# A change to a kernel

A Trainium2 kernel in Tile. Each change is traced through the code before it is run; then its result is given, and at the end why.

## The inputs

From the reference program:

~~~python
kernel_name = 'mk_prb_d2_jaxref_r4_7aa8d6'
~~~

The reference program's inputs, by name, type and shape:

~~~text
L0_attn_x: float32 [2, 2048, 256]
L0_attn_w_qkv: float32 [256, 768]
L0_attn_w_out: float32 [256, 256]
L0_ffn_w1: float32 [1024, 256]
L0_ffn_b1: float32 [1024]
L0_ffn_w2: float32 [256, 1024]
L0_ffn_b2: float32 [256]
L1_attn_time_mix_k: float32 [256]
L1_attn_time_mix_v: float32 [256]
L1_attn_time_mix_r: float32 [256]
L1_attn_W_k: float32 [256, 256]
L1_attn_W_v: float32 [256, 256]
L1_attn_W_r: float32 [256, 256]
L1_attn_W_o: float32 [256, 256]
L1_attn_time_decay: float32 [256]
L1_attn_time_first: float32 [256]
L1_ffn_router: float32 [256, 8]
L1_ffn_experts_gate: float32 [8, 256, 128]
L1_ffn_experts_up: float32 [8, 256, 128]
L1_ffn_experts_down: float32 [8, 128, 256]
L1_ffn_shared_gate: float32 [256, 256]
L1_ffn_shared_up: float32 [256, 256]
L1_ffn_shared_down: float32 [256, 256]
~~~

## The kernel

This version passes the check below. Parts that the changes do not touch are left out, as marked.

~~~python
from collections import deque
from contextlib import ExitStack, nullcontext
import numpy as np
import concourse.bass as bass
import concourse.tile as tile
from concourse import bass_isa, mybir
from concourse._compat import with_exitstack
from concourse.masks import make_identity
F32 = mybir.dt.float32
F32R = mybir.dt.float32r
F16 = mybir.dt.float16
I32 = mybir.dt.int32
# ... lines 13 to 15 left out
AX = mybir.AxisListType
PSUM = bass.MemoryType.PSUM
DRAM = bass.MemoryType.DRAM
B, T, C = 2, 2048, 256
NH, HD = 16, 16
HID = 1024
NE = 8
ED = 128
P = 128
CH = 512
NT = CH // P
NCHUNK = B * T // CH
CT = 256
N2 = CT // P
CPB = T // CH
VW = NH * 17 + 15
# ... lines 32 to 42 stand in the diff
SPQ = mybir.EngineType.SP
INPUTS = [
    "L0_attn_x", "L0_attn_w_qkv", "L0_attn_w_out", "L0_ffn_w1", "L0_ffn_b1", "L0_ffn_w2", "L0_ffn_b2",
# ... lines 46 to 50 left out
class Layer:
    def __init__(self, tc, io, out, ctx):
        self.tc, self.nc, self.io, self.out, self.ctx = tc, tc.nc, io, out, ctx
        self.V, self.S, self.G, self.PE = tc.nc.vector, tc.nc.scalar, tc.nc.gpsimd, tc.nc.tensor
        pool = lambda n, b, **k: ctx.enter_context(tc.tile_pool(name=n, bufs=b, **k))
# ... lines 56 to 66 stand in the diff
    def setup(self):
        V, G, c, dr = self.V, self.G, self.const, self.dr
        self.id32 = c("id32", [P, P])
        make_identity(self.nc, self.id32)
        self.mhalf = c("mhalf", [P, NT])
        G.memset(self.mhalf, -0.5)
        self.iota = c("iota", [P, NE])
        G.iota(self.iota, pattern=[[1, NE]], base=0, channel_multiplier=0, allow_small_or_imprecise_dtypes=True)
        self.iot = c("iot", [P, 40])
        G.iota(self.iot, pattern=[[1, 40]], base=0, channel_multiplier=0, allow_small_or_imprecise_dtypes=True)
# ... lines 77 to 81 left out
        self.xd = [dr.tile([CH, 2 * C], F16, name=f"xd{k}") for k in range(NCHUNK)]
        self.rd = [dr.tile([CH, C], F32, name=f"rd{k}") for k in range(NCHUNK)]
        self.x1d = [dr.tile([CH, C], F32, name=f"x1d{k}") for k in range(NCHUNK)]
        self.x2d = [dr.tile([CH, C], F32, name=f"x2d{k}") for k in range(NCHUNK)]
        self.cap = [CH * (b - a) for a, b in GROUPS]
        self.ntl = [-(-((2 * n + NE * (P - 1)) // P) // 2) * 2 for n in self.cap]
# ... lines 88 to 93 left out
        V = self.V
# ... lines 95 to 100 left out
        V = self.V
# ... lines 102 to 115 left out
    def split(self, hi, lo, src, s, eng=None):
        if eng is self.S:
            self.S.activation(hi, src, AF.Copy, scale=s)
        elif eng is self.G:
            self.G.tensor_scalar(hi, src, s, 1.0, ALU.mult, ALU.mult)
        else:
            self.V.tensor_scalar(hi, src, s, None, ALU.mult)
        self.V.scalar_tensor_tensor(lo, src, s, hi, ALU.mult, ALU.subtract)
    def weights_a(self, st, p0):
        nc, V, S, G, PE, io, c = self.nc, self.V, self.S, self.G, self.PE, self.io, self.const
# ... lines 126 to 143 left out
        for cc in range(2):
# ... lines 145 to 149 left out
        V.tensor_reduce(self.al1, w1, AX.X, ALU.add, apply_absolute_value=True)
        V.tensor_scalar(self.al1, self.al1, 1.0 / C, None, ALU.mult)
        al2 = c("al2", [P, 2])
        V.tensor_reduce(al2, w2, AX.X, ALU.add, apply_absolute_value=True)
# ... lines 154 to 166 left out
        self.sh = self.mulc(2.0**14, rh)
# ... lines 168 to 172 left out
        self.e0, self.r0 = self.pow2(self.amr[:, 2:3])
# ... lines 174 to 179 left out
    def weights_b(self, st):
        nc, V, S, G, PE, io, c = self.nc, self.V, self.S, self.G, self.PE, self.io, self.const
        wo = st.tile([P, 2, C], F32, name="wo")
# ... lines 183 to 196 left out
        gu = st.tile([P, NE + 2, 2, 2 * ED], F32, name="gu")
# ... lines 198 to 222 left out
        e1, r1 = self.pow2(m(3))
        self.wo = c("wo", [P, 2, 2, C], F16)
        self.split(self.wo[:, 0], self.wo[:, 1], wo, self.mulc(2.0**11, r1), S)
        self.so = self.mulc(2.0**6, self.r0)
        self.ou = self.mulc(2.0**-17, self.e0, e1)
# ... lines 228 to 237 left out
        self.gts = self.mulc(2.0**-12, e3)
        e4, r4 = self.pow2(m(8))
        ws4 = self.mulc(2.0**11, r4)
        self.fu = self.mulc(2.0**-8, e3, e3, e4)
# ... lines 242 to 259 left out
        self.gu = c("guw", [P, NE + 2, 2, 2, 2 * ED], F16)
# ... lines 261 to 265 left out
    def layernorm(self, x, xn, name):
        V, G, wk = self.V, self.G, self.sm
# ... lines 268 to 281 left out
    def mm3(self, out, lh, ll, rh, rl, start, stop, **k):
        n = len(lh)
        seq = [(lh[i], rh[i]) for i in range(n)] + [(ll[i], rh[i]) for i in range(n)] + [(lh[i], rl[i]) for i in range(n)]
        for i, (a, b) in enumerate(seq):
            self.PE.matmul(out, a, b, start=start and i == 0, stop=stop and i == len(seq) - 1, **k)
    def prepare(self, c, xp):
        nc, V, G = self.nc, self.V, self.G
        x = xp.tile([P, NT, C], F32, tag="x", name=f"x{c}", bufs=3)
        nc.sync.dma_start(x, self.io["L0_attn_x"].flatten_outer_dims()[c * CH : (c + 1) * CH].rearrange("(t p) d -> p t d", p=P))
        xn = xp.tile([P, NT, C], F32, tag="xn", name=f"xn{c}", bufs=1)
        self.layernorm(x, xn, f"a{c}")
        xhl = xp.tile([P, NT, 2 * C], F16, tag="xhl", name=f"xhl{c}")
        self.halves(xhl, xn)
        xT = xp.tile([P, 4, CH], F16, tag="xT", name=f"xT{c}")
# ... lines 296 to 301 left out
    def ffn_in(self, c, u, xp):
        S, PE = self.S, self.PE
        _, xT, h = self.s0[c]
        if u % 2 == 0:
            self.psh = self.psS.tile([P, 2, CH], F32, tag="s", name=f"psh{c}_{u}")
        ps = self.psh[:, u % 2]
        for k in range(4):
            PE.matmul(ps, self.s1T[:, k % 2, u * P : (u + 1) * P], xT[:, k], start=k == 0, stop=k == 3)
        hf = xp.tile([P, CH], F32, tag="hf", name=f"hf{c}_{u}", bufs=3)
        S.activation(hf, ps, AF.Gelu, bias=self.b1[:, u : u + 1], scale=self.al1[:, u : u + 1])
        self.split(h[:, u, 0], h[:, u, 1], hf, self.sh, self.G)
    def ffn_out(self, c, t, xp):
        V, G, PE = self.V, self.G, self.PE
        x, _, h = self.s0[c]
        ps = self.mtile(f"psr{c}_{t}")[:, 0:C]
        for u in range(8):
            for hl in range(2):
                PE.matmul(ps, h[:, u, hl, t * P : (t + 1) * P], self.s2T[:, u], start=u == 0 and hl == 0, stop=u == 7 and hl == 1)
# ... lines 320 to 322 left out
        self.nc.sync.dma_start(self.rd[c][t * P : (t + 1) * P], r)
    def stageA(self, c):
        nc, V, S, G, PE, wk = self.nc, self.V, self.S, self.G, self.PE, self.wk
        i = c % CPB
        ex = self.exact
# ... lines 328 to 340 stand in the diff
                load(t + 1)
            xT = xTs[t]
            kT = self.kv.tile([P, 4 * npk, P], SD, tag="kT", name=f"kT{nm}")
# ... lines 344 to 347 left out
            lh = [xT[:, cc] for cc in range(2)]
            ll = [xT[:, 2 + cc] for cc in range(2)]
            w = lambda hl, a, b: [self.wq[:, hl, cc, a:b] for cc in range(2)]
# ... lines 351 to 377 stand in the diff
                dup = lambda x: x.unsqueeze(2).to_broadcast([P, NH, 2, 16])
                V.tensor_copy(ks[:, :, 0:64].rearrange("p h (r e) -> p h r e", r=2)[:, :, :, 0:16], dup(rk))
# ... lines 380 to 386 stand in the diff
                    V.tensor_tensor(kr, kr, self.krun, ALU.max)
                self.krun = kr
                bd = self.sm.tile([P, NH], F32, tag="bd", name=f"bd{nm}")
                V.tensor_tensor(bd, n2[:, 0:NH], kr, ALU.add)
                V.tensor_tensor(self.bmax, self.bmax, bd, ALU.max)
# ... lines 392 to 398 stand in the diff
    def exact_rows(self, c, t, rq, rk, qT, kT, kTs):
        V, S, PE, wk = self.V, self.S, self.PE, self.wk
        nm = f"{c}_{t}"
        st = self.qk.bitcast(F32)
        qs, ks = st[:, 0], st[:, 1]
        V.tensor_scalar(qs[:, :, 0:16], rq, 0.25, None, ALU.mult)
        V.memset(qs[:, :, 16:17], 0.0)
        V.tensor_copy(ks[:, :, 0:16], rk)
        def turn(src, dsts, w):
            ps = self.mtile(f"psx{nm}_{w}")
            for g in range(4):
                PE.transpose(ps[:, g * P : (g + 1) * P], src[:, 4 * g : 4 * g + 4, :].rearrange("p a b -> p (a b)"), self.id32)
            for g, dst in enumerate(dsts):
                V.tensor_copy(dst, ps[:, g * P : (g + 1) * P])
        q = [x[:, 0, t * P : (t + 1) * P] for x in qT]
        turn(qs, q, 0)
        turn(ks, [kT[:, g] for g in range(4)], 1)
        tiles = [x for cc in range(c - c % CPB, c) for x in self.kTs[cc]] + kTs + [kT]
        m = self.sm.tile([P, NH, CPB + 1], F32, tag="xm", name=f"xm{nm}")
        V.memset(m, NEG)
        for h in range(NH):
            g, r = h // 4, slice(32 * (h % 4), 32 * (h % 4) + 32)
            past = tiles[:-1]
            for n in range(0, len(past), 4):
                ps = self.mtile(f"psm{nm}_{h}_{n}")
                k = min(4, len(past) - n)
                for j in range(k):
                    PE.matmul(ps[:, j * P : (j + 1) * P], q[g][r], past[n + j][r, g, :], start=True, stop=True)
# ... lines 427 to 433 stand in the diff
        V.tensor_scalar(qs[:, :, 16:17], qs[:, :, 16:17], -1.0, None, ALU.mult)
        turn(qs, q, 2)
    def slot(self, b, nh):
        return b if nh == 2 else b % 2 * 2 + b // 2
    def scores(self, blk, g, j, a):
        V, S, G, PE, wk = self.V, self.S, self.G, self.PE, self.wk
        c, t0, nq = blk
        c0, f0 = c - c % CPB, (c % CPB) * NT + t0
        kT = self.kTs[c0 + j // NT][j % NT]
        q0, qw, nh = max(0, j - f0) * P, nq * P, 2 * NT // nq
        s = self.psS.tile([P, nh, qw], F32, tag="s", name=f"s{c}_{t0}_{g}_{j}_{a}")
        for b in range(nh):
            h = nh * a + b
            r, n, m = (slice(32 * h, 32 * h + 32), g, 0) if self.exact else (slice(64 * (h % 2), 64 * (h % 2) + 64), 2 * g + h // 2, h // 2)
            PE.matmul(s[:, self.slot(b, nh), q0:], kT[r, n, :], self.qTs[c][g][r, m, t0 * P + q0 : t0 * P + qw], start=True, stop=True)
        if self.exact and j >= f0:
            sd = s[:, :, q0 : q0 + P]
            V.tensor_tensor(sd, sd, self.maskT.unsqueeze(1).to_broadcast([P, nh, P]), ALU.add)
        p = wk.tile([P, nh, qw], F32, tag="p", name=f"p{c}_{t0}_{g}_{j}_{a}", bufs=3)
        S.activation(p[:, :, q0:], s[:, :, q0:], AF.Exp)
        if j >= f0:
            pd = p[:, :, q0 : q0 + P]
            V.tensor_tensor(pd, pd, self.causal.unsqueeze(1).to_broadcast([P, nh, P]), ALU.mult)
        return p
    def weigh(self, blk, g, j, a, p):
        V, PE, wk = self.V, self.PE, self.wk
        c, t0, nq = blk
        c0, f0 = c - c % CPB, (c % CPB) * NT + t0
        nk, q0, qw, nh = f0 + nq, max(0, j - f0) * P, nq * P, 2 * NT // nq
        v = self.vs[c0 + j // NT][j % NT]
        if j == 0 and a == 0:
            self.pv = self.psPV.tile([P, CH], F32, tag="pv", name=f"pv{c}_{t0}_{g}")
            if g == 0:
                self.o = wk.tile([P, nq, C], F32, tag="o", name=f"o{c}_{t0}", bufs=1)
        pv, o = self.pv, self.o
        for b in range(nh):
# ... lines 470 to 479 stand in the diff
        p4 = ps[:, 0:qw].rearrange("p (t h e) -> p t h e", t=nq, e=32)
        rc = self.sm.tile([P, nq, 4], F32, tag="rc", name=f"rc{c}_{t0}_{g}")
        V.tensor_scalar(rc, p4[:, :, :, 16], 1e-30, None, ALU.max)
        V.reciprocal(rc, rc)
        for t in range(nq):
            V.tensor_tensor(
# ... lines 486 to 515 stand in the diff
        nm = f"{c}_{hf}"
        grp = next((k for k, (a, b) in enumerate(GROUPS) if a <= c < b), None)
        n0 = 0 if grp is None else (c - GROUPS[grp][0]) * NT + hf * N2
        t2 = lambda tag, shape=(P, 2, CT), dt=F32, bufs=1: wk.tile(list(shape), dt, tag=tag, name=f"{tag}{nm}", bufs=bufs)
        small = lambda n, sh, dt=F32: self.sm.tile(sh, dt, tag=n, name=f"{n}{nm}")
        rows = slice(hf * CT, (hf + 1) * CT)
        if (c, hf) in self.x1:
            x1 = self.x1[c, hf]
        else:
            x1 = t2("x1", (P, N2, C))
            nc.sync.dma_start(x1, self.x1d[c][rows].rearrange("(t p) d -> p t d", p=P))
        if n0 == 0:
            V.memset(self.cnt, 0.0)
# ... lines 529 to 550 stand in the diff
                PE.matmul(psr[:, t * NE : (t + 1) * NE], x32[:, cc, 1 + t * P : 1 + (t + 1) * P], self.rt[:, cc], start=cc == 0, stop=cc == 1)
        lg = psr[:, 0 : N2 * NE].rearrange("p (t e) -> p t e", e=NE)
        mx, pb, sm = small("rmx", [P, N2]), small("rpb", [P, N2, NE]), small("rsm", [P, N2])
        V.tensor_reduce(mx, lg, AX.X, ALU.max)
        bc = lambda x, n=NE: x.unsqueeze(2).to_broadcast([P, N2, n])
        V.tensor_tensor(pb, lg, bc(mx), ALU.subtract)
        S.activation(pb, pb, AF.Exp)
# ... lines 558 to 564 stand in the diff
            V.max_index(i8[:, t], m8[:, t], pb[:, t])
        tl = slice(n0, n0 + N2)
# ... lines 567 to 569 left out
        V.tensor_copy(cf, m8[:, :, 0:2])
        oh = small("roh", [P, N2 * 2, NE])
        ef = ei.rearrange("p t k -> p (t k)").unsqueeze(2).to_broadcast([P, N2 * 2, NE])
        V.tensor_tensor(oh, self.iota.unsqueeze(1).to_broadcast([P, N2 * 2, NE]), ef, ALU.is_equal)
# ... lines 574 to 633 stand in the diff
            V.scalar_tensor_tensor(d2[:, eh], po[:, eh], w_ap, kS[:, eh], ALU.add, ALU.subtract)
# ... lines 635 to 647 stand in the diff
        S.activation(d1, d1, AF.Exp, scale=-1.0)
# ... lines 649 to 692 stand in the diff
        p4 = ps.rearrange("p (t k n) -> p t k n", t=2, k=2)
# ... lines 694 to 700 stand in the diff
            V.tensor_tensor(th, th, p4[:, :, 1], ALU.mult)
        else:
            for t in range(2):
                V.scalar_tensor_tensor(th[:, t], th[:, t], coef[t], p4[:, t, 1], ALU.mult, ALU.mult)
        return th
# ... lines 706 to 709 left out
        return x.rearrange("p e a b c -> p (e a) b c") if len(x.shape) == 5 else x.rearrange("p e a b -> p (e a) b")
    def expert_turn(self, nm, th):
# ... lines 712 to 718 stand in the diff
        ps = self.mtile(f"psy{nm}")
        for t in range(2):
            tok = slice(t * P, (t + 1) * P)
            w = lambda hl: [self.expert(self.dn, ids[t])[:, hl]]
            self.mm3(ps[:, t * C : (t + 1) * C], [hT[:, 0, tok]], [hT[:, 1, tok]], w(0), w(1), True, True)
        return ps
    def dispatch(self, grp, nm, n0, oa, o4, xhl):
        V, G, PE = self.V, self.G, self.PE
        cap, SR = self.cap[grp], self.cap[grp] + P
        tl = slice(n0, n0 + N2)
        ei, rk = self.ei[:, tl], self.rk[:, tl]
        small = lambda n, sh, dt=F32: self.sm.tile(sh, dt, tag=n, name=f"{n}{nm}")
        ps = self.mtile(f"psrk{nm}")
        for m, mat in enumerate((self.below, self.ones)):
            PE.matmul(ps[:, m * N2 * NE : (m + 1) * N2 * NE], mat, oa.rearrange("p t e -> p (t e)"), start=True, stop=True)
        rr = small("rrr", [P, N2, NE])
        for t in range(N2):
            V.tensor_tensor(rr[:, t], ps[:, t * NE : (t + 1) * NE], self.cnt, ALU.add)
            V.tensor_tensor(self.cnt, self.cnt, ps[:, (N2 + t) * NE : (N2 + t + 1) * NE], ALU.add)
        for t in range(N2):
            V.tensor_tensor(o4[:, t], o4[:, t], rr[:, t].unsqueeze(1).to_broadcast([P, 2, NE]), ALU.mult)
        V.tensor_reduce(rk.rearrange("p t k -> p (t k)"), o4.rearrange("p t k e -> p (t k) e"), AX.X, ALU.add)
        V.tensor_scalar(rk, rk, float(cap - 1), None, ALU.min)
        po = small("rpo", [P, N2 * 2], I32)
        V.scalar_tensor_tensor(po, ei.rearrange("p t k -> p (t k)"), float(SR), rk.rearrange("p t k -> p (t k)"), ALU.mult, ALU.add)
        for t in range(N2):
            for k in range(2):
                G.indirect_dma_start(self.xsd[grp], bass.IndirectOffsetOnAxis(ap=po[:, 2 * t + k : 2 * t + k + 1], axis=0), xhl[:, t], None)
    def stageE(self, grp):
        nc, V, S, G, PE, wk = self.nc, self.V, self.S, self.G, self.PE, self.wk
        cap, SR, ntl = self.cap[grp], self.cap[grp] + P, self.ntl[grp]
        nt = cap // P
        one = lambda n, sh, dt=F32: self.cp.tile(sh, dt, tag=n, name=f"{n}{grp}{self.exact}")
# ... lines 752 to 757 left out
        V.tensor_tensor_scan(ic, self.ones1.to_broadcast([P, NE]), te, 0.0, ALU.mult, ALU.add)
        V.tensor_tensor(ex, ic, te, ALU.subtract)
        it = self.iot[:, 0:ntl].unsqueeze(2).to_broadcast([P, ntl, NE])
        b8 = lambda x: x.unsqueeze(1).to_broadcast([P, ntl, NE])
        ge, lt = (wk.tile([P, 40, NE], F32, tag="ys", name=f"{k}{grp}", bufs=2)[:, 0:ntl] for k in ("ege", "elt"))
# ... lines 763 to 769 stand in the diff
        V.tensor_reduce(ff[:, 0:ntl], lt, AX.X, ALU.add)
        V.tensor_copy(fi[:, 0:ntl], ff[:, 0:ntl])
        V.tensor_tensor(lt, it, b8(ex), ALU.subtract)
        V.tensor_scalar(te, self.iota, float(SR), None, ALU.mult)
        V.scalar_tensor_tensor(lt.rearrange("p a b -> p (a b)"), lt.rearrange("p a b -> p (a b)"), float(P), ge.rearrange("p a b -> p (a b)"), ALU.mult, ALU.mult)
        V.tensor_tensor(ge, ge, b8(te), ALU.mult)
        V.tensor_tensor(lt, lt, ge, ALU.add)
# ... lines 777 to 783 stand in the diff
        V.tensor_scalar(ex, ex, float(P), None, ALU.mult)
        pi = one(f"epi{grp}", [P, nt * 2], I32)
        ei = self.ei[:, 0:nt].rearrange("p t k -> p (t k)")
        for k in range(0, nt * 2, 8):
            V.tensor_tensor(lt[:, 0:8], b8(self.iota)[:, 0:8], ei[:, k : k + 8].unsqueeze(2).to_broadcast([P, 8, NE]), ALU.is_equal)
            V.tensor_tensor(lt[:, 0:8], lt[:, 0:8], b8(ex)[:, 0:8], ALU.mult)
            V.tensor_reduce(of[:, k : k + 8], lt[:, 0:8], AX.X, ALU.add)
# ... lines 791 to 797 stand in the diff
                n = min(8, ntl - i)
                _, self.off = nc.values_load_multi_w_load_instructions(oi[0:1, i : i + n], engines=[SPQ], min_val=0, max_val=NE * SR - P)
            xs[i] = wk.tile([P, 4, P], F16, tag="xe", name=f"xe{grp}_{i}", bufs=4)
# ... lines 801 to 809 stand in the diff
                    _, self.eid = nc.values_load_multi_w_load_instructions(fi[0:1, i : i + n], engines=[PEQ], min_val=0, max_val=NE - 1)
# ... lines 811 to 829 stand in the diff
            nc.sync.dma_start(x2, self.x2d[c][r : r + P])
            ys = []
            for k in range(2):
# ... lines 833 to 843 stand in the diff
        self.s0 = {}
        with tc.tile_pool(name="p0", bufs=1) as p0, tc.tile_pool(name="xp", bufs=2) as xp:
            with tc.tile_pool(name="wsta", bufs=1) as st:
                self.weights_a(st, p0)
                self.prepare(0, xp)
            with tc.tile_pool(name="wstb", bufs=1) as st:
                wb = self.weights_b(st)
                self.prepare(1, xp)
                z = st.tile([P, 2 * C], F16, name="z")
                V.memset(z, 0.0)
                self.zero = self.dr.tile([P, 2 * C], F16, name="zero")
                nc.sync.dma_start(self.zero, z)
                for c in range(NCHUNK):
                    for u in range(8):
# ... lines 858 to 860 left out
                        if u == 4 and c + 2 < NCHUNK:
# ... lines 862 to 875 left out
        G.affine_select(self.below, self.ones, pattern=[[1, P]], compare_op=ALU.is_ge, fill=0.0, base=-1, channel_multiplier=-1)
        self.causal = c("causal", [P, P])
        V.memset(self.causal, 1.0)
        G.affine_select(self.causal, self.causal, pattern=[[1, P]], compare_op=ALU.is_ge, fill=0.0, base=0, channel_multiplier=-1)
# ... lines 880 to 886 left out
        self.wk = self.ctx.enter_context(tc.tile_pool(name="work", bufs=1))
# ... lines 888 to 898 left out
        with tc.If(tight < 1):
            self.mask = c("mask", [P, P])
            V.memset(self.mask, 0.0)
            G.affine_select(self.mask, self.mask, pattern=[[-1, P]], compare_op=ALU.is_ge, fill=-1e30, base=0, channel_multiplier=1)
            self.maskT = c("maskT", [P, P])
            V.memset(self.maskT, 0.0)
            G.affine_select(self.maskT, self.maskT, pattern=[[1, P]], compare_op=ALU.is_ge, fill=-1e30, base=0, channel_multiplier=-1)
# ... lines 906 to 909 left out
    def ordered(self):
        e = mybir.EngineType
        names = {"p": e.PE, "a": e.Activation, "v": e.DVE, "g": e.Pool, "s": e.SP}
        return self.tc.manual_schedule(engines={names[x] for x in MANUAL}) if MANUAL else nullcontext()
# ... lines 914 to 980 stand in the diff
def rope_tables():
    inv = (np.float32(1.0) / np.float32(10000.0) ** (np.arange(0, HD, 2, dtype=np.float32) / np.float32(HD))).astype(np.float32)
# ... lines 983 to 990 left out
def kernel(**inputs):
# ... lines 992 to 996 left out
    io = {n: nc.dram_tensor(f"in_{n}", a.shape, mybir.dt.from_np(a.dtype), kind="ExternalInput").ap() for n, a in arrays.items()}
# ... lines 998 to 1002 left out
~~~

## The check

Each version is built for the chip and then run in the instruction-level simulator with its race detector on. The run must end, and the outputs must be finite and agree with the reference within bounds. A version can fail by a data race, a semaphore race, a deadlock, NaN or inf, wrong values, a read of memory that it has not written, or a refusal by the build. The simulator fills memory that was never written with NaN and refuses most reads of bytes that still belong to an earlier tile. Tile gives a tile its slot at its first write; tiles of one tag take their slots in the order in which the code first writes them, while other ready work may be reordered; a deadlock over slots is found when the kernel is built.

## Change 1, to the kernel above

~~~diff
--- before.py
+++ after.py
@@ -32,11 +32,21 @@
 EPS = 1e-5
 NEG = -3.0e38
 BOUND = 31.0
-LAG = 2
-PACE = 2000.0
-MINSTEP = 250
+LAG = 3
+PACE = 620.0
+MINSTEP = 60
 YB = 2
 MANUAL = ""
+UNIT = 900.0
+HOLD = 3500.0
+LX = 1.0
+AE = 8
+AB = 4
+OTE = "v"
+HP = 1000
+HM = 0
+PVB = 1
+PMB = 3
 GROUPS = [(0, 4), (4, 7)]
 BLOCKS = [(c, 0, NT) for c in range(NCHUNK - 1)] + [(NCHUNK - 1, 0, N2), (NCHUNK - 1, N2, N2)]
 PEQ = mybir.EngineType.PE
@@ -56,11 +66,13 @@
         self.cp = pool("const", 1)
         self.sm = pool("small", 2)
         self.psS = pool("psS", 2, space=PSUM)
-        self.psPV = pool("psPV", 1, space=PSUM)
-        self.psM = pool("psM", 3, space=PSUM)
+        self.psPV = pool("psPV", PVB, space=PSUM)
+        self.psM = pool("psM", PMB, space=PSUM)
         self.dr = pool("dr", 1, space=DRAM)
+        self.slots, self.clock = [0.0] * PMB, 0.0
     def mtile(self, name, dt=F32):
         n = CH if dt == F32 else 2 * CH
+        self.slots[self.slots.index(min(self.slots))] = self.clock + HOLD
         return self.psM.tile([P, n], dt, tag="m", name=name)
     def const(self, name, shape, dt=F32):
         return self.cp.tile(shape, dt, tag=name, name=name)
@@ -328,13 +340,13 @@
         SD = F32 if ex else F16
         npk = 1 if ex else 2
         kTs, vs = [], []
-        qT = [wk.tile([P, npk, CH], SD, tag="qT", name=f"qT{c}_{g}", bufs=6) for g in range(4)]
+        qT = [wk.tile([P, npk, CH], SD, tag="qT", name=f"qT{c}_{g}", bufs=8) for g in range(4)]
         xTs = {}
         def load(t):
             xTs[t] = wk.tile([P, 4, P], F16, tag="xTa", name=f"xTa{c}_{t}", bufs=2)
             nc.sync.dma_start_transpose(xTs[t], self.xd[c][t * P : (t + 1) * P])
         load(0)
-        yield 0
+        yield 0, 0
         for t in range(NT):
             nm = f"{c}_{t}"
             if t + 1 < NT:
@@ -351,27 +363,27 @@
             pv = self.mtile(f"psv{nm}")
             self.mm3(pv[:, 0:C], lh, ll, w(0, 2 * C, 3 * C), w(1, 2 * C, 3 * C), True, True)
             S.activation(vh[:, :, 0:16], pv[:, 0:C].rearrange("p (h e) -> p h e", e=16), AF.Copy, scale=self.wqu)
-            yield 650
+            yield 650, 0
             ps = self.mtile(f"psqk{nm}")
             self.mm3(ps, lh, ll, w(0, 0, 2 * C), w(1, 0, 2 * C), True, True)
-            ra = wk.tile([P, CH], F32, tag="ra", name=f"ra{nm}", bufs=1)
+            ra = wk.tile([P, CH], F32, tag="ra", name=f"ra{nm}", bufs=2)
             rb = wk.tile([P, CH], F32, tag="rb", name=f"rb{nm}", bufs=1)
             pos = i * NT + t
             tab = lambda k: self.cs[:, k, pos, :].rearrange("p (e t) -> p e t", t=2).unsqueeze(1).to_broadcast([P, 2 * NH, 8, 2])
             r4 = lambda x: x.rearrange("p (h e t) -> p h e t", e=8, t=2)
             V.tensor_tensor(r4(ra), r4(ps), tab(0), ALU.mult)
             V.tensor_tensor(r4(rb), r4(ps)[:, :, :, ::-1], tab(1), ALU.mult)
-            rot = wk.tile([P, CH], F32, tag="rot", name=f"rot{nm}", bufs=2)
+            rot = ra
             G.tensor_tensor(rot, ra, rb, ALU.add)
-            yield 1300
+            yield 1300, 0
             rq = rot[:, 0:C].rearrange("p (h e) -> p h e", e=16)
             rk = rot[:, C:].rearrange("p (h e) -> p h e", e=16)
             if ex:
                 self.exact_rows(c, t, rq, rk, qT, kT, kTs)
             else:
-                S.activation(ra, rot, AF.Square)
+                S.activation(rb, rot, AF.Square)
                 n2 = self.sm.tile([P, 2 * NH], F32, tag="n2", name=f"n2{nm}")
-                V.tensor_reduce(n2, ra.rearrange("p (h e) -> p h e", e=16), AX.X, ALU.add)
+                V.tensor_reduce(n2, rb.rearrange("p (h e) -> p h e", e=16), AX.X, ALU.add)
                 kr = self.sm.tile([P, NH], F32, tag="kr", name=f"kr{nm}")
                 G.partition_all_reduce(kr, n2[:, NH:], P, bass_isa.ReduceOp.max)
                 qs, ks = self.qk[:, 0], self.qk[:, 1]
@@ -380,7 +392,7 @@
                 V.tensor_tensor(ks[:, :, 16:32], rk, ks[:, :, 0:16], ALU.subtract)
                 flat = lambda x: x.rearrange("p h e -> p (h e)")
                 nc.sync.dma_start_transpose(kT, flat(ks))
-                yield 0
+                yield 0, 0
                 V.tensor_scalar(qs[:, :, 0:32].rearrange("p h (r e) -> p h r e", r=2), dup(rq), 0.25, None, ALU.mult)
                 V.scalar_tensor_tensor(qs[:, :, 32:48], rq, 0.25, qs[:, :, 0:16], ALU.mult, ALU.subtract)
                 if pos > 0:
@@ -392,7 +404,7 @@
                 V.tensor_scalar(qs[:, :, 48:49], bd.unsqueeze(2), -0.125, None, ALU.mult)
                 for g in range(4):
                     nc.sync.dma_start_transpose(qT[g][:, :, t * P : (t + 1) * P], flat(qs)[:, g * 256 : (g + 1) * 256])
-            yield 0
+            yield 0, 0
             kTs.append(kT)
             vs.append(v)
         self.kTs[c], self.vs[c], self.qTs[c] = kTs, vs, qT
@@ -427,7 +439,7 @@
                 V.tensor_reduce(m[:, h, n // 4 : n // 4 + 1], ps[:, 0 : k * P], AX.X, ALU.max)
             ps = self.mtile(f"psd{nm}_{h}")
             PE.matmul(ps[:, 0:P], q[g][r], kT[r, g, :], start=True, stop=True)
-            ra = wk.tile([P, P], F32, tag="ra", name=f"xd{nm}_{h}", bufs=1)
+            ra = wk.tile([P, P], F32, tag="rb", name=f"xd{nm}_{h}", bufs=1)
             V.tensor_tensor(ra, ps[:, 0:P], self.mask, ALU.add)
             V.tensor_reduce(m[:, h, CPB : CPB + 1], ra, AX.X, ALU.max)
         V.tensor_reduce(qs[:, :, 16:17], m, AX.X, ALU.max)
@@ -470,10 +482,13 @@
             k = nh * a + b
             h, r = 4 * g + k, 32 * k
             PE.matmul(pv[r : r + 32, q0:qw], v[:, 17 * h : 17 * h + 32], p[:, self.slot(b, nh), q0:], start=j == 0, stop=j == nk - 1, skip_group_check=True)
-        if j < nk - 1 or nh * (a + 1) < 4:
-            return
+    def finish(self, blk, g, pv, o):
+        V, PE, wk = self.V, self.PE, self.wk
+        c, t0, nq = blk
+        qw = nq * P
         oT = wk.tile([P, CH], F32, tag="oT", name=f"oT{c}_{t0}_{g}", bufs=1)
         V.tensor_copy(oT[:, 0:qw], pv[:, 0:qw])
+        yield 0, 2000
         ps = self.mtile(f"pso{c}_{t0}_{g}")
         for t in range(nq):
             PE.transpose(ps[:, t * P : (t + 1) * P], oT[:, t * P : (t + 1) * P], self.id32)
@@ -486,30 +501,36 @@
                 o[:, t, 64 * g : 64 * g + 64].rearrange("p (h e) -> p h e", e=16), p4[:, t, :, 0:16],
                 rc[:, t].unsqueeze(2).to_broadcast([P, 4, 16]), ALU.mult,
             )
+        yield 430, 0
     def stageC(self, blk, o):
         nc, V, S, PE, wk = self.nc, self.V, self.S, self.PE, self.wk
         c, t0, nq = blk
         keep = blk == BLOCKS[-1]
         if keep:
             x1 = self.x1[c, t0 // N2] = wk.tile([P, N2, C], F32, tag="x1", name=f"x1{c}_{t0}", bufs=1)
-        for t in range(nq):
-            rows = slice((t0 + t) * P, (t0 + t + 1) * P)
-            r = wk.tile([P, C], F32, tag="r0", name=f"r0{c}_{t0}_{t}", bufs=2)
-            nc.sync.dma_start(r, self.rd[c][rows])
-            oT = wk.tile([P, 2, 2 * P], F16, tag="oTs", name=f"oTs{c}_{t0}_{t}", bufs=1)
-            ps = self.mtile(f"psoc{c}_{t0}_{t}")
-            for cc in range(2):
-                PE.transpose(ps[:, cc * P : (cc + 1) * P], o[:, t, cc * P : (cc + 1) * P], self.id32)
-            self.split(oT[:, 0], oT[:, 1], ps[:, 0:C], self.so, S)
-            yield 250
-            ps = self.mtile(f"psx1{c}_{t0}_{t}")[:, 0:C]
-            f = lambda hl: [oT[:, hl, cc * P : (cc + 1) * P] for cc in range(2)]
-            w = lambda hl: [self.wo[:, hl, cc] for cc in range(2)]
-            self.mm3(ps, f(0), f(1), w(0), w(1), True, True)
-            V.scalar_tensor_tensor(x1[:, t] if keep else r, ps, self.ou, r, ALU.mult, ALU.add)
-            if not keep:
-                nc.sync.dma_start(self.x1d[c][rows], r)
-            yield 650
+        yield 0, 3000
+        f = lambda hl: [oT[:, hl, cc * P : (cc + 1) * P] for cc in range(2)]
+        w = lambda hl: [self.wo[:, hl, cc] for cc in range(2)]
+        for t in range(nq + 1):
+            if t > 0:
+                oT, r = late
+            if t < nq:
+                r1 = wk.tile([P, C], F32, tag="r0", name=f"r0{c}_{t0}_{t}", bufs=2)
+                nc.sync.dma_start(r1, self.rd[c][(t0 + t) * P : (t0 + t + 1) * P])
+                oT1 = wk.tile([P, 2, 2 * P], F16, tag="oTs", name=f"oTs{c}_{t0}_{t}", bufs=2)
+                ps = self.mtile(f"psoc{c}_{t0}_{t}")
+                for cc in range(2):
+                    PE.transpose(ps[:, cc * P : (cc + 1) * P], o[:, t, cc * P : (cc + 1) * P], self.id32)
+                self.split(oT1[:, 0], oT1[:, 1], ps[:, 0:C], self.so, S)
+                late = oT1, r1
+                yield 250, (3000 if t == 0 else 0)
+            if t > 0:
+                ps = self.mtile(f"psx1{c}_{t0}_{t - 1}")[:, 0:C]
+                self.mm3(ps, f(0), f(1), w(0), w(1), True, True)
+                V.scalar_tensor_tensor(x1[:, t - 1] if keep else r, ps, self.ou, r, ALU.mult, ALU.add)
+                if not keep:
+                    nc.sync.dma_start(self.x1d[c][(t0 + t - 1) * P : (t0 + t) * P], r)
+                yield 650, 1500
     def stageD(self, c, hf):
         nc, V, S, G, PE, wk = self.nc, self.V, self.S, self.G, self.PE, self.wk
         first = c % CPB == 0 and hf == 0
@@ -529,22 +550,40 @@
         if first:
             V.memset(self.carry, 0.0)
             V.memset(self.carry[:, 0, :], NEG)
-        yield 0
-        xn = t2("xn2", (P, N2, C))
+        yield 0, 5000
+        xn = t2("eR", (P, N2, C))
         self.layernorm(x1, xn, f"b{nm}")
         xhl = t2("xhl2", (P, N2, 2 * C), F16)
         self.halves(xhl, xn)
         xT = t2("xT2", (P, 4, CT), F16)
         for t in range(N2):
             nc.sync.dma_start_transpose(xT[:, :, t * P : (t + 1) * P], xhl[:, t])
-        yield 0
-        yield 0
+        yield 0, 0
         x32 = t2("x32", (P, 2, 1 + CT))
         V.tensor_copy(x32[:, :, 0:1], self.carry[:, 2].unsqueeze(2))
         G.tensor_tensor(x32[:, :, 1:], xT[:, 0:2], xT[:, 2:4], ALU.add)
         V.tensor_copy(self.carry[:, 2].unsqueeze(2), x32[:, :, CT:])
-        yield 0
-        yield 0
+        prev = x32[:, :, 0:CT]
+        df = t2("d1")
+        G.tensor_tensor(df, x32[:, :, 1:], prev, ALU.subtract)
+        f = lambda x: x.rearrange("p a b -> p (a b)")
+        yield 0, 12000
+        pg = [self.mtile(f"psg{nm}_{k}") for k in range(2)]
+        for k in range(2):
+            for u in range(2):
+                us = slice(u * P, (u + 1) * P)
+                self.mm3(
+                    pg[k][:, u * CT : (u + 1) * CT], [self.gu[:, NE + k, 0, cc, us] for cc in range(2)],
+                    [self.gu[:, NE + k, 1, cc, us] for cc in range(2)], [xT[:, cc] for cc in range(2)], [xT[:, 2 + cc] for cc in range(2)], True, True,
+                )
+            yield 1300, 0
+        th = t2("d2")
+        S.activation(f(th), pg[0], AF.Tanh, scale=self.gts)
+        V.scalar_tensor_tensor(f(th), f(th), 1.0, pg[0], ALU.add, ALU.mult)
+        V.tensor_tensor(f(th), f(th), pg[1], ALU.mult)
+        hT = t2("sh", (P, 2, 2, CT), F16)
+        self.split(f(hT[:, 0]), f(hT[:, 1]), f(th), 2.0**-26, S)
+        yield 0, 2000
         psr = self.mtile(f"pslg{nm}")
         for t in range(N2):
             for cc in range(2):
@@ -558,7 +597,7 @@
         V.tensor_reduce(sm, pb, AX.X, ALU.add)
         V.reciprocal(sm, sm)
         V.tensor_tensor(pb, pb, bc(sm), ALU.mult)
-        yield 200
+        yield 50, 0
         m8, i8 = small("rm8", [P, N2, 8]), small("ri8", [P, N2, 8], U32)
         for t in range(N2):
             V.max(m8[:, t], pb[:, t])
@@ -574,60 +613,42 @@
         oa = small("roa", [P, N2, NE], F16)
         o4 = oh.rearrange("p (t k) e -> p t k e", k=2)
         V.tensor_tensor(oa, o4[:, :, 0], o4[:, :, 1], ALU.add)
-        yield 0
-        yield 0
-        if grp is None:
-            cw = small("rcw", [P, N2, NE])
-            for t in range(N2):
-                V.tensor_tensor(o4[:, t], o4[:, t], m8[:, t, 0:2].unsqueeze(2).to_broadcast([P, 2, NE]), ALU.mult)
-            V.tensor_tensor(cw, o4[:, :, 0], o4[:, :, 1], ALU.add)
-            xe = [xT[:, :, t * P : (t + 1) * P] for t in range(N2)]
-            xo = xn
-            for e in range(NE):
-                ids = [e, e]
-                th = self.expert_in(f"{nm}_{e}", xe, ids, [cw[:, t, e : e + 1] for t in range(N2)])
-                yield 1300
-                hT = self.expert_turn(f"{nm}_{e}", th)
-                yield 250
-                ps = self.expert_out(f"{nm}_{e}", hT, ids)
-                f = lambda x: x.rearrange("p a b -> p (a b)")
-                V.scalar_tensor_tensor(f(xo), ps, self.fu, f(x1 if e == 0 else xo), ALU.mult, ALU.add)
-                yield 650
-            x1 = xo
-        else:
-            self.dispatch(grp, nm, n0, oa, o4, xhl)
-        yield 100
-        prev = x32[:, :, 0:CT]
-        df = t2("d1")
-        G.tensor_tensor(df, x32[:, :, 1:], prev, ALU.subtract)
         kS, vS, eR = t2("kS"), t2("vS"), t2("eR")
-        f = lambda x: x.rearrange("p a b -> p (a b)")
-        for m, (n, dst) in enumerate((("k", kS), ("v", vS), ("r", eR))):
+        def mix(m):
+            n = "kvr"[m]
             ms = wk.tile([P, 2, 2, CT], F16, tag="ms", name=f"ms{nm}{n}", bufs=2)
             mf = wk.tile([P, 2, CT], F32, tag="so", name=f"mf{nm}{n}", bufs=1)
             for cc in range(2):
                 V.scalar_tensor_tensor(mf[:, cc], df[:, cc], self.tm[:, m, cc : cc + 1], prev[:, cc], ALU.mult, ALU.add)
             self.split(ms[:, 0], ms[:, 1], mf, self.ssm, G)
-            yield 0
+            return ms
+        ms = [mix(0), mix(1)]
+        yield 0, 5000
+        for m, (n, dst) in enumerate((("k", kS), ("v", vS), ("r", eR))):
             ps = self.mtile(f"ps{n}{nm}")
             w = self.wT[n]
             for eh in range(2):
                 es = slice(eh * P, (eh + 1) * P)
                 self.mm3(
                     ps[:, eh * CT : (eh + 1) * CT], [w[:, 0, cc, es] for cc in range(2)], [w[:, 1, cc, es] for cc in range(2)],
-                    [ms[:, 0, cc] for cc in range(2)], [ms[:, 1, cc] for cc in range(2)], True, True,
+                    [ms[m][:, 0, cc] for cc in range(2)], [ms[m][:, 1, cc] for cc in range(2)], True, True,
                 )
             if n == "r":
                 V.tensor_scalar(f(eR), ps, self.nku, 88.0, ALU.mult, ALU.min)
                 S.activation(eR, eR, AF.Exp)
             else:
                 S.activation(f(dst), ps, AF.Copy, scale=self.ku)
-            yield 1300
-        Pt, Qt = t2("Pt", (P, 2, 1 + CT)), t2("Qt", (P, 2, 1 + CT))
+            if m == 0:
+                ms.append(mix(2))
+            yield 1300, (5000 if m == 1 else 0)
+        if grp is not None:
+            self.dispatch(grp, nm, n0, oa, o4, xhl)
+            yield 100, 0
+        Pt, Qt = t2("x32", (P, 2, 1 + CT)), t2("Qt", (P, 2, 1 + CT))
         V.tensor_copy(Pt[:, :, 0:1], self.carry[:, 0].unsqueeze(2))
         V.tensor_copy(Qt[:, :, 0:1], self.carry[:, 1].unsqueeze(2))
         po = Pt[:, :, 0:CT]
-        d1, d2, so, sn = t2("d1"), t2("d2"), t2("so"), t2("sn")
+        d1, d2, so, sn = t2("d1"), t2("d2"), t2("so"), kS
         for eh in range(2):
             w_ap, u_ap = self.dec[:, eh : eh + 1], self.fst[:, eh : eh + 1]
             V.tensor_tensor_scan(Pt[:, eh, 1:], w_ap.to_broadcast([P, CT]), kS[:, eh], Pt[:, eh, 0:1], ALU.add, ALU.max)
@@ -635,13 +656,13 @@
             V.tensor_scalar(d1[:, eh], kS[:, eh], u_ap, None, ALU.add)
         V.tensor_copy(self.carry[:, 0].unsqueeze(2), Pt[:, :, CT:])
         V.tensor_tensor(d1, po, d1, ALU.subtract)
-        yield 0
+        yield 0, 0
         V.tensor_scalar(sn, d2, 0.0, 30.0, ALU.max, ALU.min)
         S.activation(sn, sn, AF.Exp, scale=-1.0)
         V.tensor_scalar(d2, d2, 0.0, -30.0, ALU.min, ALU.max)
         S.activation(d2, d2, AF.Exp)
         G.tensor_tensor(sn, sn, vS, ALU.mult)
-        yield 0
+        yield 0, 0
         V.tensor_scalar(so, d1, 0.0, -30.0, ALU.min, ALU.max)
         S.activation(so, so, AF.Exp)
         V.tensor_scalar(d1, d1, 0.0, 30.0, ALU.max, ALU.min)
@@ -649,44 +670,48 @@
         for eh in range(2):
             V.tensor_tensor_scan(Qt[:, eh, 1:], d2[:, eh], sn[:, eh], Qt[:, eh, 0:1], ALU.mult, ALU.add)
         V.tensor_copy(self.carry[:, 1].unsqueeze(2), Qt[:, :, CT:])
-        yield 0
+        yield 0, 0
         G.tensor_tensor(vS, d1, vS, ALU.mult)
         V.scalar_tensor_tensor(f(d1), f(so), 1e-9, f(d1), ALU.add, ALU.add)
         V.scalar_tensor_tensor(f(d1), f(eR), 1.0, f(d1), ALU.add, ALU.mult)
         V.tensor_tensor(so, so, Qt[:, :, 0:CT], ALU.mult)
         V.reciprocal(d1, d1)
         G.tensor_tensor(so, so, vS, ALU.add)
-        yield 0
+        yield 0, 0
         V.tensor_tensor(so, so, d1, ALU.mult)
-        yh, yl = t2("d2", dt=F32R), t2("sn", dt=F32R)
+        yh, yl = t2("d2", dt=F32R), t2("kS", dt=F32R)
         V.tensor_copy(yh, so)
         V.tensor_tensor(yl, so, yh.bitcast(F32), ALU.subtract)
-        pg = [self.mtile(f"psg{nm}_{k}") for k in range(2)]
-        for k in range(2):
-            for u in range(2):
-                us = slice(u * P, (u + 1) * P)
-                self.mm3(
-                    pg[k][:, u * CT : (u + 1) * CT], [self.gu[:, NE + k, 0, cc, us] for cc in range(2)],
-                    [self.gu[:, NE + k, 1, cc, us] for cc in range(2)], [xT[:, cc] for cc in range(2)], [xT[:, 2 + cc] for cc in range(2)], True, True,
-                )
-        th = t2("kS")
-        S.activation(f(th), pg[0], AF.Tanh, scale=self.gts)
-        V.scalar_tensor_tensor(f(th), f(th), 1.0, pg[0], ALU.add, ALU.mult)
-        V.tensor_tensor(f(th), f(th), pg[1], ALU.mult)
-        yield 2600
-        hT = t2("ms", (P, 2, 2, CT), F16, 2)
-        self.split(f(hT[:, 0]), f(hT[:, 1]), f(th), 2.0**-26, S)
-        yield 0
+        if grp is None:
+            cw = small("rcw", [P, N2, NE])
+            for t in range(N2):
+                V.tensor_tensor(o4[:, t], o4[:, t], m8[:, t, 0:2].unsqueeze(2).to_broadcast([P, 2, NE]), ALU.mult)
+            V.tensor_tensor(cw, o4[:, :, 0], o4[:, :, 1], ALU.add)
+            xe = [xT[:, :, t * P : (t + 1) * P] for t in range(N2)]
+            coef = lambda e: [cw[:, t, e : e + 1] for t in range(N2)]
+            eth = self.expert_in(f"{nm}_0", xe, [0, 0], coef(0))
+            yield 1400, 2500
+            for e in range(NE):
+                ehT = self.expert_turn(f"{nm}_{e}", eth)
+                yield 250, 0
+                if e + 1 < NE:
+                    eth = self.expert_in(f"{nm}_{e + 1}", xe, [e + 1, e + 1], coef(e + 1))
+                    yield 1400, 0
+                ps = self.expert_out(f"{nm}_{e}", ehT, [e, e])
+                V.scalar_tensor_tensor(f(x1), ps, self.fu, f(x1), ALU.mult, ALU.add)
+                yield 650, 1500
+        else:
+            yield 0, 14000
         acc = self.mtile(f"acc{nm}")
         for t in range(N2):
             tok = slice(t * P, (t + 1) * P)
             a = acc[:, t * C : (t + 1) * C]
             self.mm3(a, [hT[:, 0, u, tok] for u in range(2)], [hT[:, 1, u, tok] for u in range(2)], [self.dn[:, NE + u, 0] for u in range(2)], [self.dn[:, NE + u, 1] for u in range(2)], t == 0, False, skip_group_check=True)
             self.mm3(a, [yh[:, u, tok] for u in range(2)], [yl[:, u, tok] for u in range(2)], [self.wyo[:, 0, u] for u in range(2)], [self.wyo[:, 1, u] for u in range(2)], False, True, skip_group_check=True)
-        V.scalar_tensor_tensor(f(xn), acc, self.fu, f(x1), ALU.mult, ALU.add)
+        V.scalar_tensor_tensor(f(x1), acc, self.fu, f(x1), ALU.mult, ALU.add)
         dst = self.out.flatten_outer_dims()[c * CH : (c + 1) * CH] if grp is None else self.x2d[c]
-        nc.sync.dma_start(dst[rows].rearrange("(t p) d -> p t d", p=P), xn)
-        yield 2600
+        nc.sync.dma_start(dst[rows].rearrange("(t p) d -> p t d", p=P), x1)
+        yield 2600, 0
     def expert_in(self, nm, xs, ids, coef=None):
         V, S, wk = self.V, self.S, self.wk
         ps = self.mtile(f"pse{nm}")
@@ -694,7 +719,7 @@
         for t in range(2):
             w = lambda hl: [self.expert(self.gu, ids[t])[:, hl, cc] for cc in range(2)]
             self.mm3(ps[:, t * C : (t + 1) * C], [xs[t][:, cc] for cc in range(2)], [xs[t][:, 2 + cc] for cc in range(2)], w(0), w(1), True, True)
-        th = wk.tile([P, 2, P], F32, tag="eth", name=f"eth{nm}", bufs=2)
+        th = wk.tile([P, 2, P], F32, tag="eth", name=f"eth{nm}", bufs=3)
         S.activation(th, p4[:, :, 0], AF.Tanh, scale=self.gts)
         V.scalar_tensor_tensor(th, th, 1.0, p4[:, :, 0], ALU.add, ALU.mult)
         if coef is None:
@@ -712,7 +737,7 @@
         ps = self.mtile(f"pth{nm}")
         for t in range(2):
             self.PE.transpose(ps[:, t * P : (t + 1) * P], th[:, t], self.id32)
-        hT = self.wk.tile([P, 2, 2 * P], F16, tag="ehT", name=f"ehT{nm}", bufs=2)
+        hT = self.wk.tile([P, 2, 2 * P], F16, tag="ehT", name=f"ehT{nm}", bufs=3)
         self.split(hT[:, 0], hT[:, 1], ps[:, 0 : 2 * P], 2.0**-26, self.S)
         return hT
     def expert_out(self, nm, hT, ids):
@@ -763,7 +788,7 @@
         V.tensor_tensor(lt, it, b8(ic), ALU.is_lt)
         V.tensor_tensor(ge, it, b8(ex), ALU.is_ge)
         V.tensor_tensor(ge, ge, lt, ALU.mult)
-        yield 0
+        yield 0, 0
         ff, fi = one("eff", [P, 40]), one("efi", [P, 40], I32)
         of, oi = one("eof", [P, 40]), one("eoi", [P, 40], I32)
         V.tensor_tensor(lt, ge, b8(self.iota), ALU.mult)
@@ -777,7 +802,7 @@
         V.tensor_reduce(of[:, 0:ntl], lt, AX.X, ALU.add)
         V.tensor_copy(oi[:, 0:ntl], of[:, 0:ntl])
         V.tensor_tensor(ti, te, n8, ALU.add)
-        yield 0
+        yield 0, 0
         _, at = nc.values_load_multi_w_load_instructions(ti[0:1, 0:NE], engines=[SPQ], min_val=0, max_val=NE * SR - P)
         for e in range(NE):
             nc.sync.dma_start(self.xsd[grp][bass.ds(at[e], P), :], self.zero)
@@ -791,7 +816,7 @@
         V.tensor_tensor(pi, of[:, 0 : nt * 2], self.rk[:, 0:nt].rearrange("p t k -> p (t k)"), ALU.add)
         cf = one(f"ecf{grp}", [P, nt * 2])
         V.tensor_copy(cf, self.cf[:, 0:nt].rearrange("p t k -> p (t k)"))
-        yield -1
+        yield -1, 0
         xs = {}
         def load(i):
             if i % 8 == 0:
@@ -801,9 +826,9 @@
             nc.sync.dma_start_transpose(xs[i], self.xsd[grp][bass.ds(self.off[i % 8], P), :])
         for i in range(2):
             load(i)
-        yield 0
-        hs = None
-        for i in range(0, ntl + 2, 2):
+        yield 0, 9000
+        th, hT, ids = {}, {}, {}
+        for i in range(0, ntl + 4, 2):
             if i < ntl:
                 if i % 8 == 0:
                     n = min(8, ntl - i)
@@ -811,19 +836,20 @@
                 for k in (i + 2, i + 3):
                     if k < ntl:
                         load(k)
-                ids = [self.eid[(i + t) % 8] for t in range(2)]
-                th = self.expert_in(f"{grp}_{i}", [xs.pop(i), xs.pop(i + 1)], ids)
-                yield 1400
-            if hs is not None:
-                j, tp, idp = hs
-                hT = self.expert_turn(f"{grp}_{j}", tp)
-                yield 250
-                ps = self.expert_out(f"{grp}_{j}", hT, idp)
+                ids[i] = [self.eid[(i + t) % 8] for t in range(2)]
+                th[i] = self.expert_in(f"{grp}_{i}", [xs.pop(i), xs.pop(i + 1)], ids[i])
+                yield 1400, 0
+            j = i - 2
+            if 0 <= j < ntl:
+                hT[j] = self.expert_turn(f"{grp}_{j}", th.pop(j))
+                yield 250, 0
+            j = i - 4
+            if 0 <= j < ntl:
+                ps = self.expert_out(f"{grp}_{j}", hT.pop(j), ids.pop(j))
                 ys = wk.tile([P, 2, C], F32, tag="ys", name=f"ys{grp}_{j}", bufs=2)
                 S.activation(ys.rearrange("p a b -> p (a b)"), ps, AF.Copy, scale=self.fu)
                 nc.sync.dma_start(self.yd[grp][j * P : (j + 2) * P].rearrange("(t p) d -> p t d", p=P), ys)
-                yield 650
-            hs = (i, th, ids)
+                yield 650, 0
         for n in range(nt):
             c, r = GROUPS[grp][0] + n // NT, (n % NT) * P
             x2 = wk.tile([P, C], F32, tag="x2", name=f"x2{grp}_{n}", bufs=2)
@@ -833,11 +859,11 @@
                 y = wk.tile([P, C], F32, tag=f"yg{k}", name=f"yg{k}{grp}_{n}", bufs=YB)
                 G.indirect_dma_start(y, None, self.yd[grp], bass.IndirectOffsetOnAxis(ap=pi[:, 2 * n + k : 2 * n + k + 1], axis=0))
                 ys.append(y)
-            yield 0
+            yield 0, 0
             for k in range(2):
                 V.scalar_tensor_tensor(x2, ys[k], cf[:, 2 * n + k : 2 * n + k + 1], x2, ALU.mult, ALU.add)
             nc.sync.dma_start(self.out.flatten_outer_dims()[c * CH + r : c * CH + r + P], x2)
-            yield 0
+            yield 0, 0
     def run(self):
         tc, nc, V, G = self.tc, self.nc, self.V, self.G
         self.setup()
@@ -914,67 +940,87 @@
     def body(self, exact):
         self.exact = exact
         self.kTs, self.vs, self.qTs = {}, {}, {}
+        self.clock, self.slots = 0.0, [0.0] * PMB
         for _ in self.stageA(0):
             pass
-        first, rest, side = deque(), deque(), deque()
-        nxt = None
-        def step():
-            qs = [first] if first else [q for q in (rest, side) if q]
-            if not qs:
+        first, rest, side, nxt = deque(), deque(), deque(), deque()
+        add = lambda q, g: q.append([g, 0.0])
+        def step(q):
+            if not q or q[0][1] > self.clock or min(self.slots) > self.clock:
                 return None
-            self.turn += 1
-            q = qs[self.turn % len(qs)]
-            r = next(q[0], None)
+            r = next(q[0][0], None)
             if r is None:
                 q.popleft()
-                return 0
-            if r < 0:
+                return 0.0
+            cost, wait = r
+            if cost < 0:
                 side.append(q.popleft())
-                return 0
-            return r
+                return 0.0
+            self.clock += cost
+            q[0][1] = self.clock + wait * LX
+            return cost
+        def fill():
+            self.turn += 1
+            for q in (first, (rest, side)[self.turn % 2], (side, rest)[self.turn % 2]):
+                r = step(q)
+                if r is not None:
+                    return r
+            return None
+        def drain():
+            while first or rest or side:
+                if fill() is None:
+                    self.clock += 200.0
         def weigh(blk, g, j, a, p):
             self.weigh(blk, g, j, a, p)
             c, t0, nq = blk
-            if g == 3 and (a + 1) * (2 * NT // nq) == 4 and j == (c % CPB) * NT + t0 + nq - 1:
-                (rest if blk == BLOCKS[-1] else first).append(self.stageC(blk, self.o))
-                rest.extend(self.stageD(c, h) for h in range(t0 // N2, (t0 + nq) // N2))
+            if j < (c % CPB) * NT + t0 + nq - 1 or (a + 1) * 2 < nq:
+                return
+            add(first, self.finish(blk, g, self.pv, self.o))
+            if g == 3:
+                add(rest if blk == BLOCKS[-1] else first, self.stageC(blk, self.o))
+                for h in range(t0 // N2, (t0 + nq) // N2):
+                    add(rest, self.stageD(c, h))
                 for k, (_, b) in enumerate(GROUPS):
                     if b == c + 1:
-                        rest.append(self.stageE(k))
+                        add(rest, self.stageE(k))
         self.turn, self.x1 = 0, {}
         late, credit = [], 0.0
         for blk in [(c, 0, NT) for c in range(NCHUNK)] if exact else BLOCKS:
             c, t0, nq = blk
             nk = (c % CPB) * NT + t0 + nq
             units = [(g, j, a) for g in range(4) for j in range(nk) for a in range(nq // 2)]
-            last = (c + 1) % CPB == 0
-            begin = len(units) - 2 * nk + 12 if last else 2
-            steps = 18
-            nxt = self.stageA(c + 1) if c + 1 < NCHUNK else None
-            done = 0
+            begin = len(units) - 2 * nk + AB if (c + 1) % CPB == 0 else 2
+            steps, done = 4 * NT + 1, 0
+            if c + 1 < NCHUNK and t0 + nq == NT:
+                add(nxt, self.stageA(c + 1))
             for n, (g, j, a) in enumerate(units):
                 late.append((blk, g, j, a, self.scores(blk, g, j, a)))
                 if len(late) > LAG:
                     weigh(*late.pop(0))
-                if nxt is not None and n >= begin:
-                    want = (n - begin + 1) * steps / (len(units) - begin - 3)
-                    while done < want:
-                        next(nxt, None)
+                q0 = max(0, j - (nk - nq)) * P
+                self.clock += UNIT * (nq * P - q0) / (nq * P)
+                credit = min(credit + PACE, 6000.0)
+                if nxt and n >= begin and not exact:
+                    want = (n - begin + 1) * steps / max(1, len(units) - begin - AE)
+                    while nxt and done < want:
+                        r = step(nxt)
+                        if r is None:
+                            break
+                        credit -= max(r, MINSTEP)
                         done += 1
-                credit += PACE
+                if exact:
+                    drain()
                 while credit > 0:
-                    r = step()
+                    r = fill()
                     if r is None:
-                        credit = 0.0
                         break
                     credit -= max(r, MINSTEP)
-            if nxt is not None:
-                for _ in nxt:
-                    pass
+            while nxt:
+                if step(nxt) is None:
+                    self.clock += 200.0
         while late:
             weigh(*late.pop(0))
-        while step() is not None:
-            pass
+        drain()
 @with_exitstack
 def emit(ctx: ExitStack, tc: tile.TileContext, io, out):
     Layer(tc, io, out, ctx).run()
~~~

### Trace

1. Hunks in order.
- Constants: LAG 2→3, PACE, MINSTEP, new UNIT, HOLD, LX, PVB=1, PMB=3.
- Pools: same PSUM counts. `mtile` now also books `self.slots`.
- stageA: `qT` bufs 6→8, `ra` 2, `rot = ra`, Square goes into `rb`, yields become pairs. The exact path's mask tile moves to tag `rb`.
- weigh's tail becomes the generator `finish`, which touches `pv`, `oT`, `o` and one `m` tile.
- stageC is software-pipelined, with `oTs` bufs 2.
- stageD: `xn` in tag `eR`, the shared expert earlier, new tag `sh`, Pt in `x32`, sn in `kS`, result kept in `x1`, dispatch later.
- expert_in/turn: `eth` and `ehT` bufs 3. stageE becomes three stages deep.
- body: new queues with a clock, `[generator, ready time]` entries, and `add`, `step`, `fill`, `drain`.

2. PSUM. `s` is 2 × 512 × 4 = 4096 bytes, two banks, times 2 bufs = 4. Adding `pv` 1 and `m` 3 gives 8 banks, unchanged.

3. SBUF. Removed: xn2 2048, sn 2048, Pt 2056, rot 4096. Added: qT 4096, ra 2048, oTs 1024, sh 2048, eth 1024, ehT 1024. The growth is about 1 KiB and the total is not visible, so no space finding rests on it.

4. Does LAG=3 with `p` bufs=3 lock up? Unit n+3 writes p before `weigh` of unit n appears in the code. The exp of n+3 waits for a slot. The weigh matmuls of n need p(n), `v` and `pv`, are ready, and may be taken ahead. No cycle is formed.

5. `rot = ra`: `G.tensor_tensor(rot, ra, rb, ALU.add)` is in place elementwise with equal patterns. `rb` is then overwritten by Square after the add has read it, an access order that Tile tracks. In the exact path, tag `rb` is next taken after that same add. Both hold.

6. `pv` has one slot, and `finish` may be traced after the next g has written its `pv`. The copy to `oT` needs the old pv and the oT slot, and oT is freed by transposes of an earlier finish in the same FIFO. Nothing in that chain waits on the new pv. At the batch wrap, stageA(4) may hold `m` tiles until `weigh` of g=3 frees v, but the copy for g=2 uses no `m` tile. No cycle appears.

7. `o` (bufs 1): stageC of block b stands before finish(b+1, 0) in `first`, so o's slot order is consistent. For the last block stageC is in `rest`. It begins with `yield 0, 3000` against finish's 2000, and `first` is tried first, so o is complete.

8. stageC pipeline, nq=4. t=0 makes oT1 and r1; t=1 takes `late`, makes the second pair, then consumes pair 0; t=4 consumes pair 3. Two are live at most, bufs 2. `f` reads the rebound `oT`, tile t−1, which matches row block t−1.

9. stageD tags.
- `eR`: xn's last read is `self.halves(xhl, xn)`, before eR.
- `x32`: last read in mix(2), called at m == 0, before Pt.
- `ms`: mix(2) follows the matmuls of ms[0], two live.
- `kS`: sn overwrites it after both scans and the d1/d2 lines.
- `d2`: th, then d2, then yh, each after the earlier one's last read.

These close.

10. eth/ehT: stageE holds th[i−2] and th[i], stageD(7) holds one more, so 3 of 3. ehT gives the same count. stageE's last trip is i = ntl+2, which takes j = ntl−2 out, so nothing is left over.

11. Queue order between stageC and stageD. The removed `step` had `qs = [first] if first else [...]`: while `first` held anything, `rest` never ran. That put stageC's `nc.sync.dma_start(self.x1d[c]..., r)` in the code before stageD's load. Does the new scheme keep it? `fill` tries `first`, then the other two. `step` returns None when `q[0][1] > self.clock`, and `fill` then goes on to `rest`.

12. By hand at block 0. It has 32 units, and LAG 3 means unit 31 (g=3, j=3, a=1) is weighed at n=2 of block 1. The test passes: j < 3 is false and (1+1)*2 < 4 is false. `first` receives finish(0,3) and stageC(0). `rest` receives stageD(0,0) and stageD(0,1), each with ready time 0.0. `rest` was empty before, since this is the first block.

13. Following fills, with T the clock at the first step. finish(0,3) copies pv and yields `0, 2000`, so its ready time is T+2000. The next fill finds `first` not ready and takes `rest`. stageD(0,0) has ready time 0.0, and the slot gate that just admitted finish is unchanged because that step called no `mtile`. Its `next` runs to the first yield. Key (0,0) is not in `self.x1`, so it executes `nc.sync.dma_start(x1, self.x1d[c][rows]...)` with c=0. At this point stageC(0) has not run a line.

14. Could credit or slots save it? If credit ends the loop after one step, units advance the clock by at most 900 each plus stageA costs. Even if finish proceeds first, stageC opens with `yield 0, 3000`, then `250, 3000` after t=0, all before the first x1d store at t=1. Each wait leaves `rest` eligible. `min(self.slots) > self.clock` blocks `first` and `rest` alike. Rows 128–255, which stageD(0,0) also reads, come later still, after a further 1500 wait.

15. The exact branch does the same: `drain` loops over `fill`, and the clock is only bumped when all queues are idle, so stageD(0,0) runs right after finish's first yield.

16. Does Tile repair the order? Its dependencies come from the access history in code order. A load traced before the only store has no producer, and the store would instead wait on the load. x1d[0] is a DRAM tile written nowhere else in the printed lines (each chunk has its own), so the load reads bytes never written.

17. Weighing. Steps 2 to 10 close or stay small. The finding in steps 11 to 15 holds on every schedule, in both branches, from the first chunk. The build or simulator is expected to object at that load as a read of unwritten memory. NaN propagating onward is the second reading, should the load itself be tolerated. Forecast: fails as G.

Verdict before the run: it reads memory that it has not written, or goes out of bounds (chance of passing: 6 in 100).

### Result

The version produced NaN or inf.

~~~text
NonfiniteError: x1d0_103 has 65536 nan elements, 100%
~~~

## Trying a fix

Steps 11 to 16 found it: `x1d0_103` is chunk 0's `x1d`, and 65536 is the 256 by 256 half that stageD(0,0) loads before stageC stores it. The repair makes stageD await those stores; the last stageC, also in `rest`, likewise awaits its finish.

~~~diff
--- before.py
+++ after.py
@@ -502,4 +502,5 @@
                 rc[:, t].unsqueeze(2).to_broadcast([P, 4, 16]), ALU.mult,
             )
+        self.ready.add((blk, g))
         yield 430, 0
     def stageC(self, blk, o):
@@ -509,4 +510,6 @@
         if keep:
             x1 = self.x1[c, t0 // N2] = wk.tile([P, N2, C], F32, tag="x1", name=f"x1{c}_{t0}", bufs=1)
+        while (blk, 3) not in self.ready:
+            yield 0, 200
         yield 0, 3000
         f = lambda hl: [oT[:, hl, cc * P : (cc + 1) * P] for cc in range(2)]
@@ -531,4 +534,5 @@
                 if not keep:
                     nc.sync.dma_start(self.x1d[c][(t0 + t - 1) * P : (t0 + t) * P], r)
+                    self.ready.add((c, t0 + t - 1))
                 yield 650, 1500
     def stageD(self, c, hf):
@@ -544,4 +548,6 @@
             x1 = self.x1[c, hf]
         else:
+            while (c, hf * N2 + N2 - 1) not in self.ready:
+                yield 0, 200
             x1 = t2("x1", (P, N2, C))
             nc.sync.dma_start(x1, self.x1d[c][rows].rearrange("(t p) d -> p t d", p=P))
@@ -984,5 +990,5 @@
                     if b == c + 1:
                         add(rest, self.stageE(k))
-        self.turn, self.x1 = 0, {}
+        self.turn, self.x1, self.ready = 0, {}, set()
         late, credit = [], 0.0
         for blk in [(c, 0, NT) for c in range(NCHUNK)] if exact else BLOCKS:
~~~

Both stores of a half now stand in the code before its load, in both branches, since `ready` is emptied per body. The 200 wait makes `fill` return None, so `drain` moves the clock and `first` goes on; no endless loop arises. No tile is added. Left over are a slot deadlock among `m`, `pv`, `p` and stageA tiles in the new order, or a later fault in the run, which the first fault may have hidden. Chance of passing: 72 in 100.

The patched version passed the check.

The run confirms the `x1d` guard: the load now follows both stores of its half, and the check passes; the patched version was not run on a chip. It cures the fault. A waiting stageD holds back only what stands behind it in `rest`, while stageC's later tiles may still interleave with it. The `(blk, 3)` guard on stageC was not tested alone, so its need is not proven.

## Why change 1 failed

Tile takes its dependencies from the order in which the code issues the accesses: a load waits only for stores traced before it. Only queue order put stageC's store before stageD's load. The kernel before the change kept `rest` idle, by `qs = [first] if first else [...]`, until stageC had ended.

A chip would be harmed too. The program itself loads first, so stale HBM bytes would enter the layer (not run).

The trace in hindsight. Steps 11 to 14 found the real cause, and step 12 placed it correctly: unit 31 is weighed at n=2 of block 1.

Step 15 is false in "the clock is only bumped when all queues are idle": `step` also does `self.clock += cost`. The conclusion stands.

Step 17 expected an objection "as a read of unwritten memory". The message is a `NonfiniteError` on `x1d0_103` itself: the objection came at that load, as NaN, and nothing propagated onward.

Step 7's "so o is complete" rests on a timing argument (3000 against 2000). The patched version replaces it with an explicit wait, so its pass does not show whether the timing alone would have held. Step 6 argues about slots, and the pass of the patched version fits it: the build found no deadlock there.

Step 3's growth recounts to 11264 − 10248 = 1016 bytes.

To carry over. When generator queues that used to block each other become time-gated, list every tile, in DRAM or on chip, that one generator writes and another reads. Check that something other than queue priority makes the write trace first.
